# A change to a kernel

A Trainium2 kernel in raw Bass. Each change is traced through the code before it is run; then its result is given, and at the end why.

## The inputs

From the reference program:

~~~python
kernel_name = 'mk_gnn_ffn_d1_gnn_r8_6d8924'
_drawn_inputs = setup_inputs
def setup_inputs(seed: int=0):
    np.random.seed(seed)
    _w = jnp.asarray
    def _rec_inputs():
        import jax
        import jax.numpy as jnp
        _gk = jax.random.key(seed)
        x = -0.0003713 + 1 * jax.random.normal(jax.random.fold_in(_gk, 1), (6250, 256), jnp.float32)
        src = jax.random.randint(jax.random.fold_in(_gk, 2), (200000,), 0, 6250, jnp.int32)
        dst = jax.random.randint(jax.random.fold_in(_gk, 3), (200000,), 0, 6250, jnp.int32)
        _o = jnp.argsort(dst, stable=True)
        src = src[_o]
        dst = dst[_o]
        edge_type_8 = jax.random.randint(jax.random.fold_in(_gk, 12), (200000,), 0, 8, jnp.int32)
        return (x, src, dst, edge_type_8)
    x, src, dst, edge_type_8 = _rec_inputs()
    def _L0_gnn_setup():
        import jax, jax.numpy as jnp
        import numpy as np
        N, E, D, R, L = (6250, 31250, 256, 8, 3)
        key = jax.random.key(seed)
        k = jax.random.split(key, 7)
        scale = 1.0 / np.sqrt(D)
        x = jax.random.normal(k[0], (N, D), dtype=jnp.float32)
        edge_index = jax.random.randint(k[1], (2, E), 0, N, dtype=jnp.int64)
        edge_type = jax.random.randint(k[2], (E,), 0, R, dtype=jnp.int64)
        W_rel = jax.random.normal(k[3], (L, R, D, D), dtype=jnp.float32) * scale
        W_root = jax.random.normal(k[4], (L, D, D), dtype=jnp.float32) * scale
        bias = jax.random.normal(k[5], (L, D), dtype=jnp.float32) * 0.02
        return {'x': x, 'edge_index': edge_index, 'edge_type': edge_type, 'W_rel': W_rel, 'W_root': W_root, 'bias': bias}
    _L0_gnn_all = _L0_gnn_setup()
    _L0_gnn_in = {k: v for k, v in _L0_gnn_all.items() if k in ('W_rel', 'W_root', 'bias')}
    del _L0_gnn_all
    def _L0_ffn_setup():
        import jax, jax.numpy as jnp
        import numpy as np
        EPS = 1e-08
        key = jax.random.key(seed)
        kx, kw, kb = jax.random.split(key, 3)
        B, S, K, N = (64, 512, 256, 256)
        x = jax.random.normal(kx, (B, S, K), dtype=jnp.float32)
        bound_w = np.sqrt(6.0 / K) / np.sqrt(1.0 + 5.0)
        weight = jax.random.uniform(kw, (N, K), dtype=jnp.float32, minval=-bound_w, maxval=bound_w)
        bound_b = 1.0 / np.sqrt(K)
        bias = jax.random.uniform(kb, (N,), dtype=jnp.float32, minval=-bound_b, maxval=bound_b)
        return {'x': x, 'weight': weight, 'bias': bias}
    _L0_ffn_all = _L0_ffn_setup()
    _L0_ffn_in = {k: v for k, v in _L0_ffn_all.items() if k in ('weight', 'bias')}
    del _L0_ffn_all
    return {'x': x, 'src': src, 'dst': dst, 'edge_type_8': edge_type_8, 'L0_gnn_W_rel': _L0_gnn_in['W_rel'], 'L0_gnn_W_root': _L0_gnn_in['W_root'], 'L0_gnn_bias': _L0_gnn_in['bias'], 'L0_ffn_weight': _L0_ffn_in['weight'], 'L0_ffn_bias': _L0_ffn_in['bias']}
def setup_inputs(seed=0):
    import zlib
    import numpy as np
    out = dict(_drawn_inputs(seed))
    spreads = {}
    factors = {'L0_gnn_bias': 8.0, 'L0_ffn_bias': 200.0}
    for name, (base, spread) in spreads.items():
        noise = np.random.default_rng([zlib.crc32(name.encode()), seed]).standard_normal(out[name].shape)
        drawn = base * np.exp(spread * noise) if base else spread * noise
        out[name] = jnp.asarray(drawn.astype(out[name].dtype))
    for name, factor in factors.items():
        out[name] = (out[name] * factor).astype(out[name].dtype)
    return out
~~~

## The kernel

This version passes the check below. Parts that the changes do not touch are left out, as marked.

~~~python
from contextlib import ExitStack
import concourse.bass as bass
from concourse import mybir
N, D, E, R, L = 6250, 256, 200000, 8, 3
P = 128
KH = D // P
TILES = -(-N // P)
LAST_ROWS = N - (TILES - 1) * P
NP_ = TILES * P
CH = 3
TE = CH * P
TPG = 9
GROUPS = -(-E // (TE * TPG))
# ... lines 14 to 18 left out
FULL_BLOCKS = TRIPLES // P
LAST_TRIPLES = TRIPLES - FULL_BLOCKS * P
FULL_TRIPLES = E // TE
TAIL = E - FULL_TRIPLES * TE
BATCH = 3
# ... lines 24 to 27 left out
XC = 6
XCHUNKS = 8
LN_EPS = 1e-5
LOG_EPS = 1e-8
assert TRIPLES == FULL_TRIPLES + 2 and 0 < TAIL < TE and BLOCKS == FULL_BLOCKS + 1 and TILES == XC * XCHUNKS + 1
assert WIN * R == P and GROUPS > TILES
def gnn_ffn(nc, x, src, dst, etype, w_rel, w_root, gnn_bias, ffn_w, ffn_b, out):
# ... lines 35 to 38 left out
    AX = mybir.AxisListType.X
    DVE, PE, SCALAR = mybir.EngineType.DVE, mybir.EngineType.PE, mybir.EngineType.Activation
    ds = bass.ds
    tables = [nc.dram_tensor(f"node_table{i}", [NP_, D], fp32, kind="Internal").ap() for i in range(2)]
# ... lines 43 to 45 left out
    end_dram = nc.dram_tensor("tile_end", [TILES, 1], i32, kind="Internal").ap()
    ctx = ExitStack()
    with ctx:
# ... lines 49 to 56 left out
        acc = sb("acc", [P, TILES + 1, D], fp32)
# ... lines 58 to 68 left out
        wroot = sb("wroot", [P, L, KH, D], fp32)
        bias_bc = sb("bias_bc", [P, L, D], fp32)
        fbias_bc = sb("fbias_bc", [P, D], fp32)
# ... lines 72 to 88 left out
        end_row = sb("end_row", [1, TILES + 1], i32)
        x_tile = sb("x_tile", [P, D], fp32)
        xT = sb("xT", [P, KH, P], fp32)
        new_x = sb("new_x", [P, D], fp32)
        nextT = sb("nextT", [P, KH, P], fp32)
        one_row = sb("one_row", [1, P], fp32)
        eps_col = sb("eps_col", [P, 1], fp32)
        zero_col = sb("zero_col", [P, 1], fp32)
        ident = sb("ident", [P, P], fp32)
        ident_bf = sb("ident_bf", [P, P], bf16)
        stats = sb("stats", [P, XC + 1, 6], fp32)
        moments = sb("moments", [P, TILES + 1, 2], fp32)
# ... lines 101 to 103 left out
        wmax_bc = sb("wmax_bc", [P, D], fp32)
        wmax = sb("wmax", [P, 4], fp32)
        mmax = sb("mmax", [P, 2], fp32)
        x1 = sb("x1", [P, D], fp32)
        mag = sb("mag", [P, D], fp32)
        osgn = sb("osgn", [P, D], fp32)
# ... lines 110 to 113 left out
        xres = sb("xres", [P, D], fp32)
        res = sb("res", [P, D], fp32)
# ... lines 116 to 131 left out
        banks = [ctx.enter_context(nc.psum_tensor(f"bank{i}", [P, 512], fp32)) for i in range(8)]
# ... lines 133 to 137 left out
        lns_ps, lns_sign_ps = banks[5][:, 0:D], banks[5][:, D:2 * D]
        xT_ps = banks[6][:, 0:D].rearrange("p (h n) -> p h n", h=KH)
        root_ps = banks[6][:, D:2 * D]
        nextT_ps = banks[7][:, 0:D].rearrange("p (h n) -> p h n", h=KH)
        next_ps = banks[7][:, D:2 * D]
# ... lines 143 to 175 left out
        stats_ready = sem("stats_ready")
        var_ready = sem("var_ready")
        std_ready = sem("std_ready")
        inv_ready = sem("inv_ready")
# ... lines 180 to 182 left out
        stored = sem("stored")
# ... lines 184 to 202 left out
        acc_set = sem("acc_set")
        nextT_ps_ready = sem("nextT_ps_ready")
        nextT_ready = sem("nextT_ready")
        next_ready = sem("next_ready")
        group_done = sem("group_done")
# ... lines 208 to 215 left out
        fin_ready = sem("fin_ready")
        dve_mark, act_mark = sem("dve_mark"), sem("act_mark")
        sp_mark, pe_mark = sem("sp_mark"), sem("pe_mark")
        x_res_loaded = sem("x_res_loaded")
        x1_ready = sem("x1_ready")
        dve_step = sem("dve_step")
        z_ready = sem("z_ready")
        mag_ready = sem("mag_ready")
        sgn_ready = sem("sgn_ready")
        mag_transposed = sem("mag_transposed")
        magT_ready = sem("magT_ready")
        sgnT_ready = sem("sgnT_ready")
        lns_ready = sem("lns_ready")
        osgn_ready = sem("osgn_ready")
        out_done = sem("out_done")
        out_stored = sem("out_stored")
# ... lines 232 to 237 left out
        def _(sp):
# ... lines 239 to 242 left out
            for c, (lo, hi) in enumerate(x_chunks):
                end = min(hi, TILES - 1)
# ... lines 245 to 255 left out
            sp.dma_start(bias_bc[:, :, :], gnn_bias.unsqueeze(0).to_broadcast([P, L, D])).then_inc(biases_loaded, 16)
            sp.dma_start(fbias_bc[:, :], ffn_b.unsqueeze(0).to_broadcast([P, D])).then_inc(biases_loaded, 16)
            for c, (lo, hi) in enumerate(x_chunks):
                sp.wait_ge(xn_ready, hi)
                sp.dma_start(tables[0][lo * P:hi * P, :].rearrange("(t p) d -> p t d", p=P), x_in[:, lo:hi, :]).then_inc(first_stored, 16)
# ... lines 261 to 264 left out
            for l in range(L):
                sp.dma_start(wroot[:, l, :, :], w_root[ds(l, 1), :, :].rearrange("o (h p) e -> (o p) h e", p=P)).then_inc(root_loaded, 16)
            sp.wait_ge(span_stored, 16)
            for m in range(2):
                sp.dma_start(span9[:, m, :], span_dram[m, 0:TRIPLES].rearrange("(g k) -> g k", k=TPG)).then_inc(span_loaded, 16)
# ... lines 270 to 274 left out
            sp.dma_start(place_bc[:, :, :], place_dram.unsqueeze(0).to_broadcast([P, GROUPS, 3])).then_inc(place_loaded, 16)
# ... lines 276 to 278 left out
            sp.dma_start(end_row[0:1, 1:TILES + 1], end_dram.rearrange("t o -> (t o)").unsqueeze(0)).then_inc(ends_loaded, 16)
            sp.wait_ge(first_stored, 16 * XCHUNKS)
            def load_tile(g, tile):
                sp.wait_ge(xT_ps_ready, g + 1)
                sp.sem_inc(sp_mark, 1)
                sp.dma_start(x_tile[:, :], tables[0][ds(tile * P, P), :]).then_inc(x_tile_loaded, 16)
            with sp.Fori(0, TILES) as g:
                load_tile(g, g)
            with sp.Fori(TILES, GROUPS) as g:
                load_tile(g, TILES - 1)
            for layer in range(L - 1):
# ... lines 290 to 296 stand in the diff
            def step(ins):
                count[0] += 1
                ins.then_inc(setup, 1)
                pool.wait_ge(setup, count[0])
            def iota_to(to, of, pattern, base, by_partition):
                step(pool.iota(of, pattern=pattern, base=base, channel_multiplier=by_partition))
# ... lines 303 to 306 left out
            step(pool.memset(ident[:, :], 1.0))
            step(pool.affine_select(ident[:, :], ident[:, :], pattern=[[1, P]], compare_op=ALU.is_equal,
                                    fill=0.0, base=0, channel_multiplier=-1))
            pool.tensor_copy(ident_bf[:, :], ident[:, :]).then_inc(ident_ready, 1)
# ... lines 311 to 317 left out
            iota_to(g_f[:, 0:1], iota_i[0:GROUPS, 0:1], [[0, 1]], 0, 1)
            iota_to(by_tile[:, :], iota_i[0:TILES, 0:GROUPS], [[1, GROUPS]], 1, 0)
# ... lines 320 to 322 left out
            for layer in range(L):
                if layer == 0:
                    pool.wait_ge(first_stored, 16 * XCHUNKS)
                else:
                    pool.wait_ge(stored, 16 * TILES * layer + 16)
                for g in range(GROUPS):
                    for k in range(TPG if g < GROUPS - 1 else TPG - 1):
                        n = layer * TRIPLES + g * TPG + k
                        if n >= TPG:
                            pool.wait_ge(seg_ready, n - TPG + 1)
# ... lines 333 to 339 left out
        def _(pe):
# ... lines 341 to 343 left out
            def products(to, of, hot, k=0, hot_k=0):
                for h in range(KH):
                    for j in range(CH):
                        s = (k * CH + j) * D + h * P
                        last = nc.tensor.matmul(to[:, h, :], of[:, s:s + P], hot[:, hot_k * CH + j, :], start=(j == 0), stop=(j == CH - 1))
                return last
            def rows_of(layer, g, k):
                gg = g + layer * GROUPS
                if k < TPG - 1:
                    pe.wait_ge(gathered[k], gg * (16 * CH) + 16 * CH)
                else:
                    with pe.If(g < GROUPS - 1):
                        pe.wait_ge(gathered[k], g * (16 * CH) + (layer * (GROUPS - 1) * (16 * CH) + 16 * CH))
                        pe.sem_inc(pe_mark, 1)
            def extra_products(layer, g, more):
                with pe.If(more > 0):
                    for k in range(TPG):
# ... lines 361 to 363 left out
                    with pe.Fori(0, more):
                        with pe.Fori(0, TPG):
                            with pe.Fori(0, R) as r:
                                done = pe.snap(extras, min_val=0, max_val=1 << 20)
                                pe.wait_ge(onehot_x_ready, done + 1)
                                pe.sem_inc(pe_mark, 1)
                                products(extra_ps, rows_x, onehot_x).then_inc(seg_x_ready, 1)
                                pe.wait_ge(sums_x_ready, done + 1)
                                pe.sem_inc(pe_mark, 1)
                                for h in range(KH):
                                    last = nc.tensor.matmul(extra_out, sums_x[:, h, :], wrel[:, h, ds(r * D, D)],
                                                            start=(h == 0), stop=(h == KH - 1))
                                last.then_inc(out_x_ready, 1)
                                pe.reg_add(extras, extras, 1)
                    pe.sem_inc(pe_mark, 1)
            def turn(gg):
                pe.wait_ge(x_tile_loaded, gg * 16 + 16)
                pe.wait_ge(root_used, gg + 1)
                pe.sem_inc(pe_mark, 1)
# ... lines 383 to 389 stand in the diff
                    skip_runtime_bounds_check_because="a count of tiles")
                extra_products(layer, g, more)
                for k in range(TPG):
                    n = g * TPG + (layer * TRIPLES + k)
                    if k % BATCH == 0:
                        pe.wait_ge(onehot_ready, gg * BATCHES + (k // BATCH + 1))
                    rows_of(layer, g, k)
# ... lines 397 to 402 stand in the diff
                        pe.wait_ge(root_loaded, 16 * L)
                        pe.wait_ge(xT_ready, gg + 1)
                        pe.sem_inc(pe_mark, 1)
                        for h in range(KH):
                            last = nc.tensor.matmul(root_ps, xT[:, h, :], wroot[:, 0, h, :], start=(h == 0), stop=(h == KH - 1))
                        last.then_inc(root_ready, 1)
                pe.wait_ge(rel_loaded, 32 * (layer + 1))
                pe.wait_ge(agg_ready, gg + 1)
                pe.wait_ge(group_done, gg + 1)
                pe.sem_inc(pe_mark, 1)
                for r in range(R):
                    for h in range(KH):
                        last = nc.tensor.matmul(out_ps, agg[:, h, r, 0:P], wrel[:, h, r * D:(r + 1) * D],
                                                start=(r == 0 and h == 0), stop=(r == R - 1 and h == KH - 1))
                last.then_inc(out_ready, 1)
            pe.wait_ge(ident_ready, 1)
            def turn_edges(of, first_bank):
                for j in range(CH):
                    for b in range(FULL_BLOCKS):
                        last = nc.tensor.transpose(banks[first_bank + j][:, b * P:(b + 1) * P], of[:, b, j * P:(j + 1) * P], ident[:, :])
                    last.then_inc(turned, 1)
            def turn_last(of, bank, first):
                for j in range(CH):
                    c = first + j * LAST_TRIPLES
                    last = nc.tensor.transpose(banks[bank][:, c:c + LAST_TRIPLES], of[0:LAST_TRIPLES, FULL_BLOCKS, j * P:(j + 1) * P],
                                               ident[0:LAST_TRIPLES, 0:LAST_TRIPLES])
                return last
# ... lines 430 to 434 left out
            nc.tensor.transpose(banks[3][0:2 * BLOCKS, 0:P], span[:, :, :].rearrange("p m b -> p (m b)"), ident[:, :]).then_inc(span_turned, 1)
# ... lines 436 to 445 left out
            for m in range(KH):
                for kh in range(KH):
                    nc.tensor.transpose(banks[m][:, kh * P:(kh + 1) * P], w_raw[:, m, kh * P:(kh + 1) * P], ident[:, :])
                    nc.tensor.transpose(banks[2 + m][:, :].bitcast(bf16)[:, kh * P:(kh + 1) * P],
                                        w_sgn[:, m, kh * P:(kh + 1) * P], ident_bf[:, :])
                last = nc.tensor.matmul(banks[7][:, m * P:(m + 1) * P], ones[:, :], diag[:, m, :], start=True, stop=True)
            last.then_inc(w_transposed, 1)
# ... lines 453 to 505 stand in the diff
            act.dma_start(src_raw[REST:REST + 1, FULL_BLOCKS, 0:TAIL], src[FULL_TRIPLES * TE:E].unsqueeze(0)).then_inc(src_loaded, 16)
            act.dma_start(src_raw[REST:REST + 1, FULL_BLOCKS, TAIL:TE], src[E - (TE - TAIL):E].unsqueeze(0)).then_inc(src_loaded, 16)
            act.dma_start(src_raw[REST + 1:REST + 2, FULL_BLOCKS, :], src[E - TE:E].unsqueeze(0)).then_inc(src_loaded, 16)
            for c, (lo, hi) in enumerate(x_chunks):
                act.wait_ge(var_ready, c + 1)
                nc.scalar.activation(moments[:, lo:hi, 1:2], moments[:, lo:hi, 1:2], ACT.Sqrt, bias=eps_col[:, :]).then_inc(std_ready, 1)
                act.wait_ge(shift_ready, c + 1)
                for t in range(lo, hi):
                    nc.scalar.activation(x_in[:, t, :], x_in[:, t, :], ACT.Identity, bias=shift[:, t, :],
                                         scale=moments[:, t, 1:2]).then_inc(xn_ready, 1)
            act.wait_ge(span_turned, 1)
            nc.scalar.copy(span_rows[:, :], banks[3][0:2 * BLOCKS, 0:P]).then_inc(span_taken, 1)
            for a, (to, bank) in enumerate(((code, 4), (key, 0))):
                for j in range(CH):
                    act.wait_ge(turned, 5 + a * CH + j)
                    nc.scalar.copy(to[:, 0:FULL_BLOCKS * P, j], banks[bank + j][:, :])
                    if a == 1:
                        nc.scalar.copy(key[:, TRIPLES:TRIPLES + AHEAD, j], banks[bank + j][:, 0:AHEAD])
            act.wait_ge(turned, 11)
            for a, to in enumerate((code, key)):
                cols = banks[7][:, a * CH * LAST_TRIPLES:(a + 1) * CH * LAST_TRIPLES]
                nc.scalar.copy(to[:, FULL_BLOCKS * P:TRIPLES, :], cols.rearrange("p (j t) -> p t j", j=CH)).then_inc(keys_taken, 1)
            act.wait_ge(biases_loaded, 32)
            act.wait_ge(first_stored, 16 * XCHUNKS)
            nc.scalar.copy(acc[:, :, :], bias_bc[:, 0:1, :].to_broadcast([P, TILES + 1, D])).then_inc(acc_set, 1)
            act.wait_ge(w_transposed, 1)
            for m in range(KH):
                nc.scalar.copy(wT[:, :, m * P:(m + 1) * P], banks[m][:, 0:D].rearrange("p (h n) -> p h n", h=KH))
                nc.scalar.copy(wsT[:, :, m * P:(m + 1) * P],
# ... lines 535 to 612 stand in the diff
                return acc[:, ds(t, 1), :].rearrange("p o d -> p (o d)")
            steps = [0]
            def chained(ins):
                steps[0] += 1
                ins.then_inc(prep_step, 1)
                dve.wait_ge(prep_step, steps[0])
# ... lines 619 to 621 left out
            nc.vector.memset(one_row[:, :], 1.0)
            nc.vector.memset(end_row[0:1, 0:1], 0)
            dve.sem_inc(agg_added, 3)
            dve.sem_inc(root_used, 1)
            dve.sem_inc(group_done, 1)
            def statistics(c):
                lo, hi = x_chunks[c]
                dve.wait_ge(x_loaded[c], 32 if c == XCHUNKS - 1 else 16)
                for t in range(lo, hi):
                    last = nc.vector.bn_stats(stats[:, t - lo, :], x_in[:, t, :])
                last.then_inc(stats_ready, 1)
                dve.wait_ge(stats_ready, c + 1)
                for t in range(lo, hi):
                    last = nc.vector.bn_aggr(moments[:, t, :], stats[:, t - lo, :])
                last.then_inc(var_ready, 1)
            def scales(c):
                lo, hi = x_chunks[c]
                dve.wait_ge(std_ready, c + 1)
                nc.vector.reciprocal(moments[:, lo:hi, 1:2], moments[:, lo:hi, 1:2]).then_inc(inv_ready, 1)
                dve.wait_ge(inv_ready, c + 1)
                nc.vector.scalar_tensor_tensor(shift[:, lo:hi, :], moments[:, lo:hi, 0:1], -1.0, moments[:, lo:hi, 1:2],
                                               ALU.mult, ALU.mult).then_inc(shift_ready, 1)
            statistics(0)
            scales(0)
            for c in range(1, XCHUNKS):
# ... lines 647 to 661 left out
            for b in range(BLOCKS):
                last = nc.vector.tensor_scalar(key_f[:, b, :], key_f[:, b, :], span[:, 0, b:b + 1], None, ALU.subtract)
# ... lines 664 to 676 left out
            for h in range(KH):
                last = nc.vector.tensor_scalar(diag[:, h, :], ident[:, :], wmax[:, h:h + 1], None, ALU.mult)
# ... lines 679 to 719 left out
            chained(nc.vector.scalar_tensor_tensor(by_tile[:, :], place_bc[0:TILES, :, 0], tile_f[:, 0:1], by_tile[:, :], ALU.is_lt, ALU.mult))
            chained(nc.vector.tensor_reduce(tile_f[:, 2:3], by_tile[:, :], axis=AX, op=ALU.max))
# ... lines 722 to 725 left out
            def held(g):
                if not isinstance(g, int):
                    dve.sem_inc(dve_mark, 1)
            def extra_tiles(layer, g, first, more):
                gg = g + layer * GROUPS
                with dve.If(more > 0):
                    groups = dve.snap(spread, min_val=0, max_val=1 << 20)
                    dve.wait_ge(rows_landed, groups + 1)
                    dve.wait_ge(group_done, gg + 1)
                    dve.sem_inc(dve_mark, 1)
                    with dve.Fori(0, more) as i:
                        tile = nc.s_assert_within(first + i, 0, TILES - 1, skip_runtime_bounds_check_because="the group's greatest destination lies in the last of these tiles")
                        with dve.Fori(0, TPG * R) as q:
                            k, r = q // R, q % R
                            done = dve.snap(extras, min_val=0, max_val=1 << 20)
                            nc.vector.tensor_copy(rows_x[:, :], rows[:, ds(k * (CH * D), CH * D)]).then_inc(rows_x_ready, 1)
                            nc.vector.tensor_scalar(code_x[:, :], code[:, ds(k + g * TPG, 1), :].rearrange("p o c -> p (o c)"),
                                                    tile_code[:, ds(tile * R + r, 1)], None, ALU.subtract).then_inc(code_x_ready, 1)
                            dve.wait_ge(code_x_ready, done + 1)
                            dve.wait_ge(rows_x_ready, done + 1)
                            dve.sem_inc(dve_mark, 1)
                            nc.vector.tensor_tensor(onehot_x[:, :, :], node_code[:, :].unsqueeze(1).to_broadcast([P, CH, P]),
                                                    code_x[:, :].unsqueeze(2).to_broadcast([P, CH, P]), ALU.is_equal).then_inc(onehot_x_ready, 1)
                            dve.wait_ge(seg_x_ready, done + 1)
                            dve.sem_inc(dve_mark, 1)
                            nc.vector.tensor_copy(sums_x[:, :, :], extra_ps).then_inc(sums_x_ready, 1)
                            dve.wait_ge(out_x_ready, done + 1)
                            dve.sem_inc(dve_mark, 1)
                            nc.vector.tensor_tensor(sums_of(tile), extra_out, sums_of(tile), ALU.add).then_inc(acc_x_added, 1)
                            dve.wait_ge(acc_x_added, done + 1)
                            dve.sem_inc(dve_mark, 1)
# ... lines 757 to 763 stand in the diff
                    skip_runtime_bounds_check_because="each was masked to a place in a tile")
                _, (root, first, more) = nc.values_load_multi_w_load_instructions(
                    meta_row[0:1, ds(g * META + TPG, 3)], engines=[DVE], min_val=0, max_val=TILES,
                    skip_runtime_bounds_check_because="a tile or the place behind the last one, a tile, and a count of tiles")
                first = nc.s_assert_within(first, 0, TILES - 1, skip_runtime_bounds_check_because="the tile of a node")
                extra_tiles(layer, g, first, more)
                dve.wait_ge(agg_zeroed, gg + 1)
                held(g)
                for k in range(TPG):
                    n = g * TPG + (layer * TRIPLES + k)
                    dve.wait_ge(seg_ready, n + 1)
                    dve.wait_ge(agg_added, n + 3)
                    held(g)
                    window = agg[:, :, :, ds(places[k], WIN)]
# ... lines 778 to 783 stand in the diff
                dve.wait_ge(group_done, gg + 1)
                if layer == 0:
                    dve.wait_ge(root_ready, gg + 1)
                    held(g)
                    nc.vector.tensor_tensor(sums_of(root), root_ps, sums_of(root), ALU.add).then_inc(root_used, 1)
                    dve.wait_ge(root_used, gg + 2)
                dve.wait_ge(out_ready, gg + 1)
                held(g)
# ... lines 792 to 839 stand in the diff
    import numpy as _np
    import concourse.bacc as _bacc
    from concourse import mybir as _mybir
    from concourse.bass_utils import run_bass_kernel_spmd as _run
    nc = _bacc.Bacc("TRN2", target_bir_lowering=False, num_devices=1)
# ... lines 845 to 856 left out
~~~

## The check

Each version is built for the chip and then run in the instruction-level simulator with its race detector on. The run must end, and the outputs must be finite and agree with the reference within bounds. A version can fail by a data race, a semaphore race, a deadlock, NaN or inf, wrong values, a read of memory that it has not written, or a refusal by the build. The simulator fills memory that was never written with NaN and refuses most reads of bytes that still belong to an earlier tile.

## Change 1, to the kernel above

~~~diff
--- before.py
+++ after.py
@@ -290,7 +290,7 @@
                 sp.wait_ge(out_ready, (layer + 1) * GROUPS)
                 sp.wait_ge(stored, 16 * TILES * (layer + 1) + 16)
                 load_weights(layer + 1)
-            sp.wait_ge(out_stored, 16 * TILES)
+            sp.wait_ge(out_stored, 16 * TILES + 16)
         @block.gpsimd
         def _(pool):
             count = [0]
@@ -383,7 +383,7 @@
                 for h in range(KH):
                     last = nc.tensor.transpose(xT_ps[:, h, :], x_tile[:, h * P:(h + 1) * P], ident[:, :])
                 last.then_inc(xT_ps_ready, 1)
-            def group(layer, g):
+            def group(layer, g, late=None):
                 gg = g + layer * GROUPS
                 _, (more,) = nc.values_load_multi_w_load_instructions(
                     meta_row[0:1, ds(g * META + (TPG + 2), 1)], engines=[PE], min_val=0, max_val=TILES,
@@ -397,6 +397,12 @@
                     pe.wait_ge(agg_added, n + 1)
                     pe.sem_inc(pe_mark, 1)
                     products(seg[k % 3], rows, onehot[:, k // BATCH, :, :], k, k % BATCH).then_inc(seg_ready, 1)
+                    if late and k == TPG // 3:
+                        with pe.If(g < late[0]):
+                            turn_ended(layer, late[1])
+                    if late and k == TPG - 3:
+                        with pe.If(g < late[0]):
+                            multiply_ended(layer, late[1])
                     if layer == 0 and k == TPG // 2:
                         turn(gg)
                     if layer == 0 and k == TPG - 2:
@@ -453,53 +459,63 @@
             pe.wait_ge(w_taken, 1)
             pe.wait_ge(meta_loaded, 16)
             pe.wait_ge(ends_loaded, 16)
-            def groups_of(layer, t):
-                _, (first, end) = nc.values_load_multi_w_load_instructions(
-                    end_row[0:1, ds(t, 2)], engines=[PE], min_val=0, max_val=GROUPS)
-                with pe.If(end > first):
-                    with pe.Fori(first, end) as g:
-                        group(layer, g)
-            def next_root(layer, done):
-                pe.wait_ge(fin_ready, done + 1)
-                pe.wait_ge(acc_set, done + 1)
+            def turn_ended(layer, t):
+                if layer < L - 1:
+                    done = t + layer * TILES
+                    pe.wait_ge(fin_ready, done + 1)
+                    pe.wait_ge(acc_set, done + 1)
+                    pe.sem_inc(pe_mark, 1)
+                    for h in range(KH):
+                        last = nc.tensor.transpose(nextT_ps[:, h, :], new_x[:, h * P:(h + 1) * P], ident[:, :])
+                    last.then_inc(nextT_ps_ready, 1)
+                    return
+                pe.wait_ge(sgn_ready, t + 1)
+                pe.wait_ge(mag_ready, t + 1)
                 pe.sem_inc(pe_mark, 1)
                 for h in range(KH):
-                    last = nc.tensor.transpose(nextT_ps[:, h, :], new_x[:, h * P:(h + 1) * P], ident[:, :])
-                last.then_inc(nextT_ps_ready, 1)
-                pe.wait_ge(nextT_ready, done + 1)
-                pe.sem_inc(pe_mark, 1)
-                nc.tensor.matmul(next_ps, one_row[:, :], bias_bc[0:1, layer + 1, :], start=True, stop=False)
-                for h in range(KH):
-                    last = nc.tensor.matmul(next_ps, nextT[:, h, :], wroot[:, layer + 1, h, :], start=False, stop=(h == KH - 1))
-                last.then_inc(next_ready, 1)
-            for layer in range(L - 1):
-                with pe.Fori(0, TILES) as t:
-                    groups_of(layer, t)
-                    with pe.If(t > 0):
-                        next_root(layer, t + (layer * TILES - 1))
-                    pe.sem_inc(pe_mark, 1)
-                next_root(layer, layer * TILES + TILES - 1)
-            with pe.Fori(0, TILES) as t:
-                groups_of(L - 1, t)
-                pe.wait_ge(sgn_ready, t + 1)
-                for h in range(KH):
                     nc.tensor.transpose(sgn_ps[:, h, :], sgn[:, h * P:(h + 1) * P], ident_bf[:, :])
-                pe.wait_ge(mag_ready, t + 1)
                 for h in range(KH):
                     last = nc.tensor.transpose(mag_ps[:, h, :], mag[:, h * P:(h + 1) * P], ident[:, :])
                 last.then_inc(mag_transposed, 1)
+            def multiply_ended(layer, t):
+                if layer < L - 1:
+                    pe.wait_ge(nextT_ready, t + (layer * TILES + 1))
+                    pe.sem_inc(pe_mark, 1)
+                    nc.tensor.matmul(next_ps, one_row[:, :], bias_bc[0:1, layer + 1, :], start=True, stop=False)
+                    for h in range(KH):
+                        last = nc.tensor.matmul(next_ps, nextT[:, h, :], wroot[:, layer + 1, h, :], start=False, stop=(h == KH - 1))
+                    last.then_inc(next_ready, 1)
+                    return
+                pe.wait_ge(sgnT_ready, t + 1)
                 pe.wait_ge(magT_ready, t + 1)
+                pe.sem_inc(pe_mark, 1)
                 for h in range(KH):
                     nc.tensor.matmul(lns_ps, magT[:, h, :], wT[:, h, :], start=(h == 0), stop=(h == KH - 1))
-                pe.wait_ge(sgnT_ready, t + 1)
                 for h in range(KH):
                     last = nc.tensor.matmul(lns_sign_ps, sgnT[:, h, :], wsT[:, h, :], start=(h == 0), stop=(h == KH - 1))
                 last.then_inc(lns_ready, 1)
+            for layer in range(L):
+                first = pe.value_load(end_row[0:1, 1:2], min_val=1, max_val=GROUPS)
+                with pe.Fori(0, first) as g:
+                    group(layer, g)
+                with pe.Fori(1, TILES) as t:
+                    _, (start, end) = nc.values_load_multi_w_load_instructions(
+                        end_row[0:1, ds(t, 2)], engines=[PE], min_val=0, max_val=GROUPS)
+                    with pe.If(end > start):
+                        with pe.Fori(start, end) as g:
+                            group(layer, g, (start + 1, t - 1))
+                    with pe.Else():
+                        turn_ended(layer, t - 1)
+                        multiply_ended(layer, t - 1)
+                    pe.sem_inc(pe_mark, 1)
+                turn_ended(layer, TILES - 1)
+                multiply_ended(layer, TILES - 1)
         @block.scalar
         def _(act):
             def sums_of(t):
                 return acc[:, ds(t, 1), :].rearrange("p o d -> p (o d)")
             act.sem_inc(stored, 16)
+            act.sem_inc(out_stored, 16)
             act.wait_ge(src_padded, 1)
             act.dma_start(src_raw[:, 0:FULL_BLOCKS, :], src[0:FULL_EDGES].rearrange("(b p e) -> p b e", p=P, e=TE)).then_inc(src_loaded, 16)
             act.dma_start(src_raw[0:REST, FULL_BLOCKS, :], src[FULL_EDGES:FULL_TRIPLES * TE].rearrange("(p e) -> p e", e=TE)).then_inc(src_loaded, 16)
@@ -535,78 +551,94 @@
                                banks[2 + m][:, :].bitcast(bf16)[:, 0:D].rearrange("p (h n) -> p h n", h=KH))
             nc.scalar.copy(wmax_bc[:, :], banks[7][:, 0:D]).then_inc(w_taken, 1)
             act.wait_ge(ends_loaded, 16)
-            def group(layer, g):
+            def group(layer, g, late=None):
                 gg = g + layer * GROUPS
+                if late:
+                    with act.If(g < late[0]):
+                        ended(layer, late[1])
                 if layer == 0:
                     act.wait_ge(xT_ps_ready, gg + 2)
                     act.sem_inc(act_mark, 1)
                     nc.scalar.copy(xT[:, :, :], xT_ps).then_inc(xT_ready, 1)
+                if late and layer < L - 1:
+                    with act.If(g < late[0]):
+                        next_sums(layer, late[1])
                 act.wait_ge(out_ready, gg + 1)
                 act.sem_inc(act_mark, 1)
                 nc.scalar.copy(agg[:, :, :, :].rearrange("p h r s -> p (h r s)"),
                                zero_col[:, :].to_broadcast([P, KH * R * SLOTS])).then_inc(agg_zeroed, 1)
-            def groups_of(layer, t):
-                _, (first, end) = nc.values_load_multi_w_load_instructions(
-                    end_row[0:1, ds(t, 2)], engines=[SCALAR], min_val=0, max_val=GROUPS)
-                with act.If(end > first):
-                    with act.Fori(first, end) as g:
-                        group(layer, g)
-                return end
-            def turned_tile(done):
-                act.wait_ge(nextT_ps_ready, done + 1)
-                act.sem_inc(act_mark, 1)
-                nc.scalar.copy(nextT[:, :, :], nextT_ps).then_inc(nextT_ready, 1)
-            def next_sums(t, done):
+            def next_sums(layer, t):
+                done = t + layer * TILES
                 act.wait_ge(next_ready, done + 1)
                 act.sem_inc(act_mark, 1)
                 nc.scalar.copy(sums_of(t), next_ps).then_inc(acc_set, 1)
-            for layer in range(L - 1):
-                with act.Fori(0, TILES) as t:
+            def ended(layer, t, last=False):
+                if layer < L - 1:
                     done = t + layer * TILES
-                    end = groups_of(layer, t)
-                    with act.If(t > 0):
-                        turned_tile(t + (layer * TILES - 1))
-                    act.wait_ge(group_done, end + (layer * GROUPS + 1))
-                    act.wait_ge(stored, done * 16 + 16)
+                    act.wait_ge(nextT_ps_ready, done + 1)
                     act.sem_inc(act_mark, 1)
-                    nc.scalar.activation(new_x[:, :], sums_of(t), ACT.Relu).then_inc(fin_ready, 1)
-                    act.wait_ge(fin_ready, done + 1)
-                    act.sem_inc(act_mark, 1)
-                    act.dma_start(tables[(layer + 1) % 2][ds(t * P, P), :], new_x[:, :]).then_inc(stored, 16)
-                    with act.If(t > 0):
-                        before = nc.s_assert_within(t - 1, 0, TILES - 2, skip_runtime_bounds_check_because="the branch is taken for tiles that have one in front")
-                        next_sums(before, t + (layer * TILES - 1))
-                    act.sem_inc(act_mark, 1)
-                turned_tile(layer * TILES + TILES - 1)
-                next_sums(TILES - 1, layer * TILES + TILES - 1)
-            act.dma_start(xres[:, :], x[0:P, :]).then_inc(x_res_loaded, 16)
-            with act.Fori(0, TILES) as t:
-                groups_of(L - 1, t)
+                    nc.scalar.copy(nextT[:, :, :], nextT_ps).then_inc(nextT_ready, 1)
+                    return
                 act.wait_ge(var_ready, t + (XCHUNKS + 1))
+                act.sem_inc(act_mark, 1)
                 nc.scalar.activation(moments[:, TILES, 1:2], moments[:, TILES, 1:2], ACT.Sqrt, bias=eps_col[:, :]).then_inc(std_ready, 1)
+                if not last:
+                    with act.If(t < TILES - 2):
+                        row = nc.s_assert_within(t * P + P, P, (TILES - 2) * P, skip_runtime_bounds_check_because="the branch is taken where a full tile follows")
+                        act.dma_start(xres[:, :], x[ds(row, P), :]).then_inc(x_res_loaded, 16)
+                    with act.Else():
+                        act.dma_start(xres[0:LAST_ROWS, :], x[(TILES - 1) * P:N, :]).then_inc(x_res_loaded, 16)
                 act.wait_ge(z_ready, t + 1)
+                act.sem_inc(act_mark, 1)
                 nc.scalar.activation(sgn[:, :], z[:, :], ACT.Sign).then_inc(sgn_ready, 1)
                 act.wait_ge(mag_transposed, t + 1)
+                act.sem_inc(act_mark, 1)
                 nc.scalar.copy(magT[:, :, :], mag_ps).then_inc(magT_ready, 1)
                 nc.scalar.copy(sgnT[:, :, :], sgn_ps).then_inc(sgnT_ready, 1)
                 act.wait_ge(lns_ready, t + 1)
+                act.sem_inc(act_mark, 1)
                 nc.scalar.activation(osgn[:, :], lns_sign_ps, ACT.Sign).then_inc(osgn_ready, 1)
                 act.wait_ge(out_done, t + 1)
                 act.sem_inc(act_mark, 1)
-                with act.If(t < TILES - 1):
-                    row = nc.s_assert_within(t * P, 0, (TILES - 2) * P, skip_runtime_bounds_check_because="the branch is taken for the full tiles alone")
+                if last:
+                    act.dma_start(out[(TILES - 1) * P:N, :], res[0:LAST_ROWS, :]).then_inc(out_stored, 16)
+                else:
+                    row = nc.s_assert_within(t * P, 0, (TILES - 2) * P, skip_runtime_bounds_check_because="the last tile comes behind the loop")
                     act.dma_start(out[ds(row, P), :], res[:, :]).then_inc(out_stored, 16)
-                with act.Else():
-                    act.dma_start(out[(TILES - 1) * P:N, :], res[0:LAST_ROWS, :]).then_inc(out_stored, 16)
-                act.wait_ge(out_stored, t * 16 + 16)
+            def finish_sums(layer, t, end):
+                done = t + layer * TILES
+                act.wait_ge(group_done, end + (layer * GROUPS + 1))
+                act.wait_ge(stored, done * 16 + 16)
                 act.sem_inc(act_mark, 1)
-                with act.If(t < TILES - 2):
-                    row = nc.s_assert_within(t * P + P, P, (TILES - 2) * P, skip_runtime_bounds_check_because="the branch is taken where a full tile follows")
-                    act.dma_start(xres[:, :], x[ds(row, P), :]).then_inc(x_res_loaded, 16)
-                with act.Else():
-                    act.dma_start(xres[0:LAST_ROWS, :], x[(TILES - 1) * P:N, :]).then_inc(x_res_loaded, 16)
+                nc.scalar.activation(new_x[:, :], sums_of(t), ACT.Relu).then_inc(fin_ready, 1)
+                act.wait_ge(fin_ready, done + 1)
                 act.sem_inc(act_mark, 1)
-            act.wait_ge(x_res_loaded, 16 * (TILES + 1))
+                act.dma_start(tables[(layer + 1) % 2][ds(t * P, P), :], new_x[:, :]).then_inc(stored, 16)
+            for layer in range(L):
+                if layer == L - 1:
+                    act.dma_start(xres[:, :], x[0:P, :]).then_inc(x_res_loaded, 16)
+                first = act.value_load(end_row[0:1, 1:2], min_val=1, max_val=GROUPS)
+                with act.Fori(0, first) as g:
+                    group(layer, g)
+                if layer < L - 1:
+                    finish_sums(layer, 0, first)
+                with act.Fori(1, TILES) as t:
+                    _, (start, end) = nc.values_load_multi_w_load_instructions(
+                        end_row[0:1, ds(t, 2)], engines=[SCALAR], min_val=0, max_val=GROUPS)
+                    with act.If(end > start):
+                        with act.Fori(start, end) as g:
+                            group(layer, g, (start + 1, t - 1))
+                    with act.Else():
+                        ended(layer, t - 1)
+                        if layer < L - 1:
+                            next_sums(layer, t - 1)
+                    if layer < L - 1:
+                        finish_sums(layer, t, end)
+                    act.sem_inc(act_mark, 1)
+                ended(layer, TILES - 1, last=True)
+                if layer < L - 1:
+                    next_sums(layer, TILES - 1)
+            act.wait_ge(x_res_loaded, 16 * TILES)
         @block.vector
         def _(dve):
             def sums_of(t):
@@ -757,7 +789,7 @@
                             dve.reg_add(extras, extras, 1)
                     dve.reg_add(spread, spread, 1)
                     dve.sem_inc(dve_mark, 1)
-            def group(layer, g):
+            def group(layer, g, late=None):
                 gg = g + layer * GROUPS
                 _, places = nc.values_load_multi_w_load_instructions(
                     meta_row[0:1, ds(g * META, TPG)], engines=[DVE], min_val=0, max_val=P - 1,
@@ -778,6 +810,12 @@
                     nc.vector.tensor_tensor(window, seg[k % 3].rearrange("p h (r w) -> p h r w", r=R), window, ALU.add).then_inc(agg_added, 1)
                     if k % BATCH == BATCH - 1:
                         make_onehots(g + 1, k // BATCH).then_inc(onehot_ready, 1)
+                    if late and k < BATCH:
+                        with dve.If(g < late[0]):
+                            (normalise, magnitudes, scaled)[k](late[1])
+                    if late and k == TPG - 2:
+                        with dve.If(g < late[0]):
+                            result(late[1])
                 dve.wait_ge(agg_added, g * TPG + (layer * TRIPLES + TPG + 3))
                 held(g)
                 nc.vector.tensor_tensor(agg[:, :, :, 0:WIN], agg[:, :, :, 0:WIN], agg[:, :, :, P:SLOTS], ALU.add).then_inc(agg_ready, 1)
@@ -792,48 +830,71 @@
                 nc.vector.scalar_tensor_tensor(sums_of(first), out_ps, in_first[:, ds(g, 1)], sums_of(first), ALU.mult, ALU.add)
                 nc.vector.scalar_tensor_tensor(sums_of(first + 1), out_ps, in_second[:, ds(g, 1)], sums_of(first + 1),
                                                ALU.mult, ALU.add).then_inc(group_done, 1)
-            def groups_of(layer, t):
-                _, (start, end) = nc.values_load_multi_w_load_instructions(
-                    end_row[0:1, ds(t, 2)], engines=[DVE], min_val=0, max_val=GROUPS)
-                with dve.If(end > start):
-                    with dve.Fori(start, end) as g:
-                        group(layer, g)
-                return end
+            def link(t, k, ins):
+                ins.then_inc(dve_step, 1)
+                dve.wait_ge(dve_step, t * 7 + (k + 1))
+                dve.sem_inc(dve_mark, 1)
+            def normalise(t):
+                dve.wait_ge(x_res_loaded, t * 16 + 16)
+                dve.sem_inc(dve_mark, 1)
+                nc.vector.scalar_tensor_tensor(x1[:, :], sums_of(t), 0.0, xres[:, :], ALU.max, ALU.add).then_inc(x1_ready, 1)
+                dve.wait_ge(x1_ready, t + 1)
+                dve.sem_inc(dve_mark, 1)
+                nc.vector.bn_stats(stats[:, 0, :], x1[:, :]).then_inc(stats_ready, 1)
+                dve.wait_ge(stats_ready, t + (XCHUNKS + 1))
+                dve.sem_inc(dve_mark, 1)
+                nc.vector.bn_aggr(moments[:, TILES, :], stats[:, 0, :]).then_inc(var_ready, 1)
+            def magnitudes(t):
+                dve.wait_ge(std_ready, t + (XCHUNKS + 1))
+                dve.sem_inc(dve_mark, 1)
+                nc.vector.reciprocal(moments[:, TILES, 1:2], moments[:, TILES, 1:2]).then_inc(inv_ready, 1)
+                dve.wait_ge(inv_ready, t + (XCHUNKS + 1))
+                dve.sem_inc(dve_mark, 1)
+                nc.vector.tensor_scalar(z[:, :], x1[:, :], moments[:, TILES, 0:1], moments[:, TILES, 1:2],
+                                        ALU.subtract, ALU.mult).then_inc(z_ready, 1)
+                dve.wait_ge(z_ready, t + 1)
+                dve.sem_inc(dve_mark, 1)
+                link(t, 0, nc.vector.scalar_tensor_tensor(mag[:, :], z[:, :], -1.0, z[:, :], ALU.mult, ALU.max))
+            def scaled(t):
+                link(t, 1, nc.vector.tensor_scalar(mag[:, :], mag[:, :], LOG_EPS, None, ALU.add))
+                link(t, 2, nc.vector.reduce_max(mmax[:, 0:1], mag[:, :], AX))
+                link(t, 3, nc.vector.reciprocal(mmax[:, 1:2], mmax[:, 0:1]))
+                nc.vector.tensor_scalar(mag[:, :], mag[:, :], mmax[:, 1:2], None, ALU.mult).then_inc(mag_ready, 1)
+                link(t, 4, nc.vector.tensor_tensor(x1[:, :], x1[:, :], fbias_bc[:, :], ALU.add))
+            def result(t):
+                dve.wait_ge(osgn_ready, t + 1)
+                dve.sem_inc(dve_mark, 1)
+                link(t, 5, nc.vector.scalar_tensor_tensor(z[:, :], lns_ps, mmax[:, 0:1], wmax_bc[:, :], ALU.mult, ALU.mult))
+                link(t, 6, nc.vector.tensor_tensor(z[:, :], z[:, :], osgn[:, :], ALU.mult))
+                dve.wait_ge(out_stored, t * 16 + 16)
+                dve.sem_inc(dve_mark, 1)
+                nc.vector.tensor_tensor(res[:, :], z[:, :], x1[:, :], ALU.add).then_inc(out_done, 1)
+            def tile_end(t):
+                normalise(t)
+                magnitudes(t)
+                scaled(t)
+                result(t)
             for layer in range(L - 1):
                 dve.wait_ge(acc_set, layer * TILES + 1)
                 for g in range(GROUPS):
                     group(layer, g)
             dve.wait_ge(acc_set, (L - 1) * TILES + 1)
-            def link(t, k, ins):
-                ins.then_inc(dve_step, 1)
-                dve.wait_ge(dve_step, t * 7 + (k + 1))
-            with dve.Fori(0, TILES) as t:
-                end = groups_of(L - 1, t)
-                dve.wait_ge(x_res_loaded, t * 16 + 16)
-                dve.wait_ge(group_done, end + ((L - 1) * GROUPS + 1))
+            first = dve.value_load(end_row[0:1, 1:2], min_val=1, max_val=GROUPS)
+            with dve.Fori(0, first) as g:
+                group(L - 1, g)
+            with dve.Fori(1, TILES) as t:
+                _, (start, end) = nc.values_load_multi_w_load_instructions(
+                    end_row[0:1, ds(t, 2)], engines=[DVE], min_val=0, max_val=GROUPS)
+                with dve.If(end > start):
+                    with dve.Fori(start, end) as g:
+                        group(L - 1, g, (start + 1, t - 1))
+                with dve.Else():
+                    dve.wait_ge(group_done, end + ((L - 1) * GROUPS + 1))
+                    dve.sem_inc(dve_mark, 1)
+                    tile_end(t - 1)
                 dve.sem_inc(dve_mark, 1)
-                nc.vector.scalar_tensor_tensor(x1[:, :], sums_of(t), 0.0, xres[:, :], ALU.max, ALU.add).then_inc(x1_ready, 1)
-                dve.wait_ge(x1_ready, t + 1)
-                nc.vector.bn_stats(stats[:, 0, :], x1[:, :]).then_inc(stats_ready, 1)
-                dve.wait_ge(stats_ready, t + (XCHUNKS + 1))
-                dve.sem_inc(dve_mark, 1)
-                nc.vector.bn_aggr(moments[:, TILES, :], stats[:, 0, :]).then_inc(var_ready, 1)
-                dve.wait_ge(std_ready, t + (XCHUNKS + 1))
-                nc.vector.reciprocal(moments[:, TILES, 1:2], moments[:, TILES, 1:2]).then_inc(inv_ready, 1)
-                dve.wait_ge(inv_ready, t + (XCHUNKS + 1))
-                nc.vector.tensor_scalar(z[:, :], x1[:, :], moments[:, TILES, 0:1], moments[:, TILES, 1:2],
-                                        ALU.subtract, ALU.mult).then_inc(z_ready, 1)
-                dve.wait_ge(z_ready, t + 1)
-                link(t, 0, nc.vector.scalar_tensor_tensor(mag[:, :], z[:, :], -1.0, z[:, :], ALU.mult, ALU.max))
-                link(t, 1, nc.vector.tensor_scalar(mag[:, :], mag[:, :], LOG_EPS, None, ALU.add))
-                link(t, 2, nc.vector.reduce_max(mmax[:, 0:1], mag[:, :], AX))
-                link(t, 3, nc.vector.reciprocal(mmax[:, 1:2], mmax[:, 0:1]))
-                nc.vector.tensor_scalar(mag[:, :], mag[:, :], mmax[:, 1:2], None, ALU.mult).then_inc(mag_ready, 1)
-                link(t, 4, nc.vector.tensor_tensor(x1[:, :], x1[:, :], fbias_bc[:, :], ALU.add))
-                dve.wait_ge(osgn_ready, t + 1)
-                link(t, 5, nc.vector.scalar_tensor_tensor(z[:, :], lns_ps, mmax[:, 0:1], wmax_bc[:, :], ALU.mult, ALU.mult))
-                link(t, 6, nc.vector.tensor_tensor(z[:, :], z[:, :], osgn[:, :], ALU.mult))
-                nc.vector.tensor_tensor(res[:, :], z[:, :], x1[:, :], ALU.add).then_inc(out_done, 1)
+            dve.wait_ge(group_done, L * GROUPS + 1)
+            tile_end(TILES - 1)
 _INS = ["x", "src", "dst", "edge_type_8", "L0_gnn_W_rel", "L0_gnn_W_root", "L0_gnn_bias", "L0_ffn_weight", "L0_ffn_bias"]
 _OUTS = [((N, D), "float32")]
 def kernel(**inputs):
~~~

### Trace

1. The diff in order.
 - SP: the final wait rises from `16 * TILES` to `16 * TILES + 16` on `out_stored`.
 - PE: `group` gains `late`. It calls `turn_ended` after k = 3 and `multiply_ended` after k = 6, under `g < late[0]`. `next_root` and the last-layer tail become these two functions, touching bank 7 (`nextT_ps`, `next_ps`), bank 5 (`lns_ps`, `lns_sign_ps`), `sgn_ps` and `mag_ps`.
 - ACT: `out_stored` gets 16 at the start. `group` calls `ended` first and `next_sums` after the xT copy. `finish_sums` holds the Relu and the table store. The `xres` load moves ahead of `z_ready`.
 - DVE: `group` calls `normalise`, `magnitudes`, `scaled` after k = 0, 1, 2 and `result` after k = 7. The last-layer loop peels tile 0 and ends with `tile_end(TILES - 1)`. The wait on `group_done` in front of the x1 line moves.

2. Counts. N = 6250 gives TILES = 49.
 - `out_stored` starts at 16 and takes 49 stores, so it ends at 16*49 + 16 = 800, which SP awaits. `result(t)` waits `t * 16 + 16`: 16 at t = 0, which is the seed, and 784 at t = 48, so `res` is not overwritten before its previous store has landed.
 - `xres` is loaded once before the loop and once in each `ended` for t = 0..47, 49 loads in all, matching `16 * TILES`. At t = 46 the row start is 47*128 = (TILES - 2)*P; at t = 47 the Else loads the short tile.
 - `dve_step`: k runs 0..6 across the stages, seven per tile, agreeing with `t * 7 + (k + 1)`.

3. Can the last layer deadlock? Take the first group of tile t.
 - DVE k = 0 gives `var_ready`; ACT in `ended` gives `std_ready`; DVE k = 1 gives `z_ready`; DVE k = 2 gives `mag_ready`.
 - PE at k = 3 has issued products 3. Its `agg_added` wait of n + 1, with three seeded, needs adds only through k = 0. It then waits for `mag_ready`, which needs segments 0..2 only.
 - ACT copies `magT` and `sgnT`; PE multiplies after k = 6; DVE reaches k = 7 once products 7 exist, and PE issues those after `lns_ready`.
 - ACT then sees `out_done` and goes on to `out_ready` and the zeroing. DVE's `agg_zeroed` wait for this group was met by ACT's previous group, so no cycle forms.

4. Layers 0 and 1. ACT waits for `nextT_ps_ready` (PE, k = 3), then in layer 0 for `xT_ps_ready` gg + 2 (PE turn, k = 4), then for `next_ready` (PE, k = 6). PE waits for `xT_ready` only at k = 7. ACT's xT copy needs nothing of k = 6, so this order runs through. `finish_sums(t)` waits for `group_done` at end + layer*GROUPS + 1 before reading the tile, so ACT's read of `acc` is ordered.

5. Bank 7: does `turn_ended` write `nextT_ps` while ACT still reads `next_ps`? It waits `acc_set` at done + 1. One increment comes from the bias copy and one from each `next_sums`, so the preceding read has finished. In `multiply_ended`, `nextT_ready` shows that ACT has read `nextT_ps`. Bank 5: the two groups run one after the other, and the first is complete before the second's start clears bits. The next tile's multiply follows DVE's and ACT's reads through `mag_ready`. The aliases of `sgn_ps`, `mag_ps` and `seg` are left out, so nothing is concluded about collisions among them.

6. Is the earlier `xres` load safe? `normalise` waits for `x1_ready` before `bn_stats`, and `var_ready` comes later still. ACT waits for `var_ready`, so the x1 instruction has finished reading `xres`. `sgn` reads `z` before DVE's link 5 overwrites it, through `osgn_ready`. Both hold.

7. Who orders `sums_of(t - 1)` for `normalise`? The old code had `dve.wait_ge(group_done, end + ((L - 1) * GROUPS + 1))` before the x1 line. The new Else branch and the final tile keep such a wait. The path inside `group` runs `normalise(late[1])`, whose first wait is `dve.wait_ge(x_res_loaded, t * 16 + 16)`. The writer is the end of the preceding group: `scalar_tensor_tensor(sums_of(first), ...)` and the second one, `.then_inc(group_done, 1)`.

8. Run it with t = 1 and the first tile ending at group s. Group s - 1 ends with the two accumulator writes, the second raising `group_done` to 2*GROUPS + s + 1. Group s then passes these waits before `normalise(0)`:
 - `agg_zeroed` gg + 1: ACT produced it after `out_ready` gg, the same event that released the accumulator writes; it does not follow them.
 - `seg_ready` n + 1: PE's products 0 wait on one-hots made at k = 2 of group s - 1 and on `agg_added` n + 1, both issued before the writes.
 - `agg_added` n + 3: all n earlier adds, again before the writes.
 - `extra_tiles` waits `group_done`, but only where `more > 0`.
 - `x_res_loaded` 16: the load at the start of the layer.

9. Is there a later DVE increment to carry the order? The k = 0 window add is issued after the accumulator writes, but its `agg_added` is first awaited at k = 1, behind `normalise`. The group's own `dve.wait_ge(group_done, gg + 1)` stands after the nine trips. PE's identical wait is also behind them. Therefore no semaphore edge leads from the writes to the x1 read.

10. Does queue order on the Vector engine close it? The Trainium skill, on VectorE's perf modes, says the pipeline drain does not make a same-engine read-after-write safe. It does measure that one intervening op removes the stale read, and the window add intervenes here, so silicon might return right numbers. The race detector judges ordering, however, and this kernel waits on DVE's own semaphores for such reads, for example `x1_ready` and `link`. The gap recurs for every non-empty tile from 1 to 48 whose first group has no extra tiles.

11. Weighing: counts, the cross-engine handshakes and the `xres`, `res` and bank 7 reuse close. The read of `acc` by `normalise` after k = 0 lacks the `group_done` wait that both of its sibling paths hold, and that is met on every schedule. The expected failure is a data race on `acc` between the previous group's accumulation and the x1 instruction. The remaining doubt is whether the detector credits in-order execution with an instruction between.

Verdict before the run: it fails with a data race (chance of passing: 21 in 100).

### Result

The version failed with a data race.

~~~text
RaceCondition: Single-core race (core 0)
READ(acc) without proper synchronization with prior op WRITE(acc) which is DVE instruction #2005, but this READ is only synchronized with DVE instructions through #2004.
Prior Instruction I-41718 : DVE TensorScalarPtr out=[dt.float32@acc_set:R[DVE_tmp_41716][[12800, 128], [1, 256]]] in=[dt.float32@bank3_set:[[512, 128], [1, 256]], dt.float32@in_first_set:R[DVE_tmp_41721][[58, 128], [1, 1]], dt.float32@acc_set:R[DVE_tmp_41716][[12800, 128], [1, 256]]] op0=AluOpType.mult reverse0=False op1=AluOpType.add reverse1=False apply_transpose=False is_tensor_scalar_addr=False is_scalar_tensor_tensor=True is_tensor_tensor_scan=False negate_second_output=False 
Current Instruction I-41923 : DVE TensorScalarPtr out=[dt.float32@x1_set:[[256, 128], [1, 256]]] in=[dt.float32@acc_set:R[DVE_tmp_41928][[12800, 128], [1, 256]], 0, dt.float32@xres_set:[[256, 128], [1, 256]]] op0=AluOpType.max reverse0=False op1=AluOpType.add reverse1=False apply_transpose=False is_tensor_scalar_addr=False is_scalar_tensor_tensor=True is_tensor_tensor_scan=False negate_second_output=False  update:S[x1_ready]++1
~~~

## Trying a fix

Steps 7 to 9 found it: DVE #2005 (I-41718, using `in_first`) is the preceding group's first accumulator write; I-41923 is the x1 read in `normalise`, ordered only through #2004. The path inside `group` needs `group_done` at `gg + 1` at k = 0.

~~~diff
--- before.py
+++ after.py
@@ -813,4 +813,6 @@
                     if late and k < BATCH:
                         with dve.If(g < late[0]):
+                            if k == 0:
+                                dve.wait_ge(group_done, gg + 1)
                             (normalise, magnitudes, scaled)[k](late[1])
                     if late and k == TPG - 2:
~~~

With one seed and one increment per group, `gg + 1` means the preceding group's second accumulator write, and the first before it, has finished. The increment is already issued when the wait stands, so no deadlock follows, and the next one comes after the wait. The remaining doubt is a hidden second fault, likely in the left-out placement of `sgn_ps` and `mag_ps`; the printed reuse of `x1`, `z`, `mag` and `osgn` appears ordered where no tile is empty. Chance of passing: 83 in 100.

The patched version passed the check.

The pass confirms the forecast: `group_done` at `gg + 1` in front of `normalise` cures the fault, in the simulator alone, as the patched version was not run on a chip. The edge repeats one already present where `extra_tiles` or an empty tile's Else branch has waited. The change's late stages stay in their trips. The first try's doubt about `sgn_ps` and `mag_ps` rested on left-out lines; the pass shows no fault there.

## Why change 1 failed

The rule comes from the message: a read of `acc` must be synchronised with the write before it, even on one engine. Before the change, the last layer's loop itself waited for `group_done` in front of x1, so every group of the tile had closed.

On a chip, harm is unlikely but not run: the Trainium skill's VectorE page measured that one intervening op removes the stale read, and the k = 0 window add always intervenes.

The trace in hindsight. The trace's prediction was right. Steps 7 to 9 decided it, and they hold. One sentence is too wide: step 10 has the gap recur for every non-empty tile whose first group has no extra tiles, but behind an empty tile the Else branch has already waited for `group_done` at that same `start`. Recounted: 58 groups of 9 give 522 triples; the seed plus 2*GROUPS + s groups gives 2*GROUPS + s + 1; `out_stored` ends at 800.

The doubt in steps 10 and 11, whether the detector credits in-order execution with an op between, is settled: it does not. Step 5 left collisions among `sgn_ps`, `mag_ps` and `seg` open, because their lines are left out; the patched version's pass shows no fault there in the simulator.

To carry over. When a tail is moved into the next iteration of a software pipeline, check on every path that each access which the old waits ordered is still ordered, by the moved wait or by another one that covers it. This includes waits on the engine's own semaphore, because this detector does not accept the Vector engine's program order for a read after a write.
